# A change to a kernel

A Trainium2 kernel in raw Bass for eight cores. Each change is traced through the code before it is run; then its result is given, and at the end why.

## The inputs

From the reference program:

~~~python
kernel_name = 'mk_seq_postln_d1_jaxref_2048_bb01e1'
def setup_inputs(seed: int = 0):
    np.random.seed(seed)
    _w = jnp.asarray
    def _L0_attn_setup():
        import jax, jax.numpy as jnp
        import numpy as np
        D_MODEL = 2048
        N_HEADS = 16
        HEAD_DIM = D_MODEL // N_HEADS
        WINDOW = 256
        G = 16
        LN_EPS = 1e-05
        def _sparse_mask(T, dtype=jnp.float32):
            i = jnp.arange(T)[:, None]
            j = jnp.arange(T)[None, :]
            band = (j <= i) & (j >= i - WINDOW + 1)
            neg = jnp.array(-jnp.inf, dtype)
            mask = jnp.full((G + T, G + T), neg, dtype)
            mask = mask.at[:G, :].set(0.0)
            mask = mask.at[:, :G].set(0.0)
            mask = mask.at[G:, G:].set(jnp.where(band, jnp.array(0.0, dtype), neg))
            return mask
        key = jax.random.key(seed)
        ks = jax.random.split(key, 6)
        B, T, D = (2, 2048, D_MODEL)
        s = 1.0 / np.sqrt(D)
        return {'x': jax.random.normal(ks[0], (B, T, D), jnp.float32), 'global_tokens': jax.random.normal(ks[1], (1, G, D), jnp.float32) * 0.02, 'ln_scale': jnp.ones((D,), jnp.float32), 'ln_bias': jnp.zeros((D,), jnp.float32), 'Wq': jax.random.normal(ks[2], (D, D), jnp.float32) * s, 'Wk': jax.random.normal(ks[3], (D, D), jnp.float32) * s, 'Wv': jax.random.normal(ks[4], (D, D), jnp.float32) * s, 'Wo': jax.random.normal(ks[5], (D, D), jnp.float32) * s}
    _L0_attn_in = _L0_attn_setup()
    def _L0_ffn_setup():
        import jax, jax.numpy as jnp
        import numpy as np
        DIM = 2048
        HID = 5632
        ZERO_POINT = 128.0
        def _qlinear(x, wq, scale):
            W = (wq.astype(jnp.float32) - ZERO_POINT) * scale[:, None]
            return jnp.einsum('bsd,hd->bsh', x, W)
        key = jax.random.key(seed)
        ks = jax.random.split(key, 7)
        B, S = (4, 2048)
        sg = jax.random.uniform(ks[1], (HID,)) * (0.02 / np.sqrt(DIM)) + 0.0001
        su = jax.random.uniform(ks[3], (HID,)) * (0.02 / np.sqrt(DIM)) + 0.0001
        sd = jax.random.uniform(ks[5], (DIM,)) * (0.02 / np.sqrt(HID)) + 0.0001
        return {'x': jax.random.normal(ks[0], (B, S, DIM), dtype=jnp.float32), 'wq_gate': jax.random.randint(ks[2], (HID, DIM), 0, 256, dtype=jnp.int32), 's_gate': sg, 'wq_up': jax.random.randint(ks[4], (HID, DIM), 0, 256, dtype=jnp.int32), 's_up': su, 'wq_down': jax.random.randint(ks[6], (DIM, HID), 0, 256, dtype=jnp.int32), 's_down': sd}
    _L0_ffn_in = _L0_ffn_setup()
    _d = {
        "L0_attn_x": _L0_attn_in["x"],
        "L0_attn_global_tokens": _L0_attn_in["global_tokens"],
        "L0_attn_ln_scale": _L0_attn_in["ln_scale"],
        "L0_attn_ln_bias": _L0_attn_in["ln_bias"],
        "L0_attn_Wq": _L0_attn_in["Wq"],
        "L0_attn_Wk": _L0_attn_in["Wk"],
        "L0_attn_Wv": _L0_attn_in["Wv"],
        "L0_attn_Wo": _L0_attn_in["Wo"],
        "L0_ffn_wq_gate": _L0_ffn_in["wq_gate"],
        "L0_ffn_s_gate": _L0_ffn_in["s_gate"],
        "L0_ffn_wq_up": _L0_ffn_in["wq_up"],
        "L0_ffn_s_up": _L0_ffn_in["s_up"],
        "L0_ffn_wq_down": _L0_ffn_in["wq_down"],
        "L0_ffn_s_down": _L0_ffn_in["s_down"],
    }
    _x0 = _d["L0_attn_x"]
    _d["L0_attn_x"] = jax.random.normal(jax.random.fold_in(jax.random.key(seed), 1), (8, 2048, 2048), dtype=_x0.dtype)
    del _x0
    return _d
~~~

## The kernel

This version passes the check below. Parts that the changes do not touch are left out, as marked.

~~~python
import numpy as np
import ml_dtypes
import concourse.bass as bass
import concourse.mybir as mybir
from concourse.bass_utils import run_bass_kernel_spmd
F32 = mybir.dt.float32
BF16 = mybir.dt.bfloat16
I32 = mybir.dt.int32
AX = mybir.AxisListType
AF = mybir.ActivationFunctionType
ALU = mybir.AluOpType
bfdt = ml_dtypes.bfloat16
D = 2048
T = 2048
NH = 16
HD = 128
G = 16
HID = 5632
NHB = HID // 128
NCK = NHB // 4
WIN = 256
NT = T // 128
NB = T // 512
ND = D // 128
EPS = 1e-5
QSCALE = float(HD) ** -0.5
NEG = -1.0e30
KB = 1024
SW = 400
class Sem:
    def __init__(self, nc, name):
        self.g = nc.semaphore(name)
        self.h = self.g.__enter__()
        self.n = 0
    @property
    def tok(self):
        return (self, self.n)
class Queues:
    def __init__(self, done):
        self.done = done
        self.q = {w: [] for w in ("pe", "dve", "act", "sp", "pool")}
        self.seen = {}
    def _need(self, who, toks):
        need = []
        for tk in toks:
            if tk is not None and tk[1] > self.seen.get((who, tk[0]), 0):
                self.seen[(who, tk[0])] = tk[1]
                need.append(tk)
        return need
    def op(self, who, fn, *toks, inc=True):
        need = self._need(who, toks)
        sem = self.done[who] if inc else None
        if sem is not None:
            sem.n += 1
        self.q[who].append((need, fn, sem, 1))
        return (sem, sem.n) if sem is not None else None
    def dma(self, who, sem, out, in_, *toks):
        need = self._need(who, toks)
        sem.n += 16
        self.q[who].append((need, lambda e: e.dma_start(out=out, in_=in_), sem, 16))
        return (sem, sem.n)
    def wait(self, who, *toks):
        self.q[who].append((self._need(who, toks), None, None, 0))
    def emit(self, blk):
        for who, put in (("pe", blk.tensor), ("dve", blk.vector), ("act", blk.scalar),
                         ("sp", blk.sync), ("pool", blk.gpsimd)):
            def body(e, items=self.q[who]):
                for need, fn, sem, k in items:
                    for s, n in need:
                        e.wait_ge(s.h, n)
                    if fn is not None:
                        ins = fn(e)
                        if sem is not None:
                            ins.then_inc(sem.h, k)
            put(body)
def build_nc():
    nc = bass.Bass("TRN2", target_bir_lowering=False)
    x_in = nc.dram_tensor("x", [T, D], F32, kind="ExternalInput").ap()
    g_in = nc.dram_tensor("g", [128, ND * G], F32, kind="ExternalInput").ap()
    lnw_in = nc.dram_tensor("lnw", [128, ND], F32, kind="ExternalInput").ap()
    lnb_in = nc.dram_tensor("lnb", [128, ND], F32, kind="ExternalInput").ap()
    wq_in = nc.dram_tensor("wq", [NH, 128, D], F32, kind="ExternalInput").ap()
    wk_in = nc.dram_tensor("wk", [NH, 128, D], F32, kind="ExternalInput").ap()
    wv_in = nc.dram_tensor("wv", [NH // 2, 128, ND * 256], F32, kind="ExternalInput").ap()
    wo_in = nc.dram_tensor("wo", [4, 128, ND * 512], F32, kind="ExternalInput").ap()
    wg_in = nc.dram_tensor("wg", [NHB, 128, D], I32, kind="ExternalInput").ap()
    wu_in = nc.dram_tensor("wu", [NHB, 128, D], I32, kind="ExternalInput").ap()
    wd_in = nc.dram_tensor("wd", [4, NCK, 128, 2048], I32, kind="ExternalInput").ap()
    sg_in = nc.dram_tensor("sgv", [128, NHB], F32, kind="ExternalInput").ap()
    su_in = nc.dram_tensor("suv", [128, NHB], F32, kind="ExternalInput").ap()
    sd_in = nc.dram_tensor("sdv", [128, D], F32, kind="ExternalInput").ap()
    id_in = nc.dram_tensor("ident", [128, 128], BF16, kind="ExternalInput").ap()
    mk_in = nc.dram_tensor("mask", [128, 256], F32, kind="ExternalInput").ap()
    out_dram = nc.dram_tensor("out", [T, D], F32, kind="ExternalOutput").ap()
    r2_dram = nc.dram_tensor("r2sp", [T, D], F32, kind="Internal").ap()
    ao_dram = nc.dram_tensor("aosp", [NH, 128, T], BF16, kind="Internal").ap()
    v2_dram = nc.dram_tensor("v2sp", [4, 8, 128, 512], F32, kind="Internal").ap()
    def sems(name, n):
        return [Sem(nc, "%s%d" % (name, i)) for i in range(n)]
    s_c = sems("s_c", 4)
    s_g = Sem(nc, "s_g")
    s_sd = Sem(nc, "s_sd")
    s_x = sems("s_x", 4)
    s_wqk = sems("s_wqk", 4)
    s_wv = Sem(nc, "s_wv")
    s_ao = sems("s_ao", 2)
    s_wos = sems("s_wos", 4)
    s_aob = sems("s_aob", 4)
    s_xr = sems("s_xr", 2)
    s_r2s = sems("s_r2s", 2)
    s_gu = sems("s_gu", 3)
    s_wd = sems("s_wd", 10)
    s_v2s = sems("s_v2s", 8)
    s_v2l = sems("s_v2l", 2)
    s_r2l = sems("s_r2l", 2)
    s_r2b = sems("s_r2b", 8)
    s_out = sems("s_out", 2)
    Q = Queues({"pe": Sem(nc, "s_pe"), "dve": Sem(nc, "s_dve"), "act": Sem(nc, "s_act"),
                "sp": None, "pool": Sem(nc, "s_pool")})
    op, dma = Q.op, Q.dma
    from contextlib import ExitStack
    outer = ExitStack()
    def sba(name, cols, dt):
        return outer.enter_context(nc.sbuf_tensor(name, [128, cols], dt))
    ident = sba("identt", 128, BF16)
    lnw = sba("lnwt", ND, F32)
    lnb = sba("lnbt", ND, F32)
# ... lines 128 to 131 left out
    pb = [outer.enter_context(nc.psum_tensor("pb%d" % i, [128, 512], F32)) for i in range(8)]
    base = (nc.sbuf_base + 63) // 64 * 64
    def at(name, cols, dt, off):
        return nc.alloc_sbuf_tensor_at(name, [128, cols], dt, offset=base + off)
    X2, HM, GU, WD, TP, SD = 0, 64 * KB, 152 * KB, 176 * KB, 192 * KB, 196 * KB
    xnfm = at("xnfmt", ND * T, BF16, X2)
    xt = [at("xt%d" % i, D, F32, HM + 8 * KB * i) for i in range(4)]
    n1 = [at("n1t%d" % i, D, BF16, HM + 32 * KB + 4 * KB * i) for i in range(8)]
    wqk = [at("wqkt%d" % i, D, BF16, HM + 64 * KB + 4 * KB * i) for i in range(4)]
    wvt = at("wvt", ND * 256, BF16, WD + 8 * KB)
    qb = [at("qbt%d" % i, T, BF16, GU + (16 - 16 * i) * KB) for i in range(2)]
    kb = [at("kbt%d" % i, T, BF16, GU + (20 - 16 * i) * KB) for i in range(2)]
    vb = [at("vbt%d" % i, NT * 256, BF16, (WD, GU + 8 * KB)[i]) for i in range(2)]
    A0 = HM + 80 * KB
    sm = [at("smx%d" % i, SW, F32, A0 + 1600 * i) for i in range(3)]
    pt = [at("ptt%d" % i, 512, BF16, A0 + 4800 + 1024 * i) for i in range(3)]
    A1 = TP
    pn = [at("pnt%d" % i, 512, BF16, A1 + 1024 * i) for i in range(3)]
    aostg = [at("aostg%d" % i, 512, BF16, A1 + 3072 + 1024 * i) for i in range(2)]
    vg = [at("vgt%d" % i, 256, BF16, A1 + 5120 + 512 * i) for i in range(2)]
    kg = [at("kgt%d" % i, G, BF16, A1 + 6144 + 64 * i) for i in range(2)]
    rsum = [at("rsumt%d" % i, 4, F32, A1 + 6272 + 32 * i) for i in range(3)]
    mask = at("maskt", 256, F32, A1 + 6400)
    g_fm = at("g_fmt", ND * G, BF16, A1 + 7424)
    xn2 = [at("xn2t%d" % p, ND * 1024, BF16, X2 + 32 * KB * p) for p in range(2)]
    hmid = at("hmidt", NHB * 1024, BF16, HM)
    woT = at("woTt", 4 * ND * 512, BF16, HM)
    aob = [at("aobt%d" % i, NH * 256, BF16, o) for i, o in enumerate(
        (HM + 64 * KB, HM + 72 * KB, X2 + 56 * KB, HM + 80 * KB))]
    gut = [(at("wgt%d" % i, D, BF16, GU + 8 * KB * i),
            at("wut%d" % i, D, BF16, GU + 8 * KB * i + 4 * KB)) for i in range(3)]
    n2t = [at("n2t%d" % i, D, BF16, SD + 4 * KB * i) for i in range(2)]
    wdt = [at("wdt%d" % i, D, BF16, WD + 4 * KB * i) for i in range(4)]
    wdt += [at("wdx%d" % i, D, BF16, GU + 4 * KB * i) for i in range(6)]
    v1t = [at("v1t%d" % i, D, F32, WD + 8 * KB * i) for i in range(2)]
# ... lines 167 to 172 left out
    def stat_slot(i):
        o = i * 32
        return dict(st=smt[:, o:o + 24], ag=smt[:, o + 24:o + 26], mean=smt[:, o + 24:o + 25],
                    var=smt[:, o + 25:o + 26], sq=smt[:, o + 26:o + 27],
                    rstd=smt[:, o + 27:o + 28], blk=lambda k: smt[:, o + 6 * k:o + 6 * k + 6])
    def rstd_of(sl, *toks):
        t1 = op("dve", lambda e: e.bn_aggr(sl["ag"], sl["st"]), *toks)
        t2 = op("act", lambda e: e.activation(sl["sq"], sl["var"], AF.Sqrt,
                                              bias=epsv[:, 0:1]), t1)
        return op("dve", lambda e: e.reciprocal(sl["rstd"], sl["sq"]), t2)
    def rstd_exp_ln(sl, *toks):
        t1 = op("dve", lambda e: e.bn_aggr(sl["ag"], sl["st"]), *toks)
        t2 = op("act", lambda e: e.activation(sl["sq"], sl["var"], AF.Ln, bias=epsv[:, 0:1]), t1,
                t_eps)
        return op("act", lambda e: e.activation(sl["rstd"], sl["sq"], AF.Exp, scale=-0.5), t2)
    t_id = dma("act", s_c[0], ident[:, :], id_in[:, :])
    dma("act", s_c[1], lnw[:, :], lnw_in[:, :])
    t_ln = dma("act", s_c[1], lnb[:, :], lnb_in[:, :])
    t_mask = dma("act", s_c[2], mask[:, :], mk_in[:, :])
    t_eps = op("dve", lambda e: e.memset(epsv[:, :], EPS))
    for b in pn + vg:
        t_zero = op("dve", lambda e, b=b: e.memset(b[:, :], 0.0))
    t_x1 = {}
    t_n1 = {}
    t_n1free = {}
    t_wqk = {}
    t_wqkfree = {}
    t_wv = {}
    t_wvfree = {}
    def load_x1(tt):
        t_x1[tt] = dma("sp", s_x[tt % 4], xt[tt % 4][:, :], x_in[tt * 128:(tt + 1) * 128, :],
                       t_n1.get(tt - 4))
    def wslot(h, q):
        return 2 * (h % 2) + q
    def load_wqk(h, *toks):
        for q, src in ((0, wk_in), (1, wq_in)):
            s = wslot(h, q)
            t_wqk[(h, q)] = dma("pool", s_wqk[s], wqk[s][:, :], src[h],
                                t_wqkfree.get((h - 2, q)), *toks)
    def load_wv(j):
        t_wv[j] = dma("pool", s_wv, wvt[:, :], wv_in[j], t_wvfree.get(j - 1))
    for tt in range(4):
        load_x1(tt)
    t_g = dma("pool", s_g, g_fm[:, :], g_in[:, :])
    load_wqk(0, t_x1[2])
    load_wv(0)
    bfree = {}
    t_rstd1 = {}
    def ln1_stats(tt):
        sl = stat_slot(tt % 4)
        for e4 in range(4):
            t1 = op("dve", lambda e, e4=e4: e.bn_stats(
                sl["blk"](e4), xt[tt % 4][:, e4 * 512:(e4 + 1) * 512]), t_x1[tt])
        t_rstd1[tt] = rstd_exp_ln(sl, t1)
    def ln1_norm(tt):
        sl = stat_slot(tt % 4)
        t_n1[tt] = op("dve", lambda e: e.tensor_scalar(
            n1[tt % 8][:, :], xt[tt % 4][:, :], sl["mean"], sl["rstd"], ALU.subtract, ALU.mult),
            t_rstd1[tt], t_n1free.get(tt - 8))
        if tt + 4 < NT:
            load_x1(tt + 4)
    t_xn = {}
    trb = {k: pb[k][:, :].bitcast(BF16) for k in (2, 3, 4, 5, 6, 7)}
    def transposed(tiles, banks):
        n = len(tiles)
        per = 4 // n
        w = n * 128
        for g in range(ND // per):
            k, who = banks[g % len(banks)]
            def f(e, g=g, k=k):
                for m in range(per):
                    for i, tt in enumerate(tiles):
                        c = g * per + m
                        o = (m * n + i) * 128
                        ins = e.transpose(trb[k][:, o:o + 128],
                                          n1[tt % 8][:, c * 128:(c + 1) * 128], ident[:, :])
                return ins
            t1 = op("pe", f, t_id, *[t_n1[tt] for tt in tiles], bfree.get(k))
            for tt in tiles:
                t_n1free[tt] = t1
            for m in range(per):
                c = g * per + m
                dst = xnfm[:, c * T + tiles[0] * 128:c * T + tiles[0] * 128 + w]
                src = trb[k][:, m * w:(m + 1) * w]
                if who == "act":
                    t2 = op("act", lambda e, c=c, dst=dst, src=src: e.activation(
                        dst, src, AF.Identity, scale=lnw[:, c:c + 1], bias=lnb[:, c:c + 1]),
                        t1, t_ln)
                else:
                    t2 = op("dve", lambda e, c=c, dst=dst, src=src: e.tensor_scalar(
                        dst, src, lnw[:, c:c + 1], lnb[:, c:c + 1], ALU.mult, ALU.add), t1, t_ln)
            bfree[k] = t2
            t_xn.setdefault(tiles[0] // 4, {})[who] = t2
            yield 4
    t_kq = {}
    t_kg = {}
    t_v = {}
    t_vg = {}
    t_s = {}
    t_pv = {}
    npj = [0]
    def pj_bank():
        npj[0] += 1
        return (0, 1)[npj[0] % 2]
    def proj_kq(h, q, b):
        w = wqk[wslot(h, q)]
        bank = pj_bank()
        dst = (kb, qb)[q][h % 2]
        for dc in range(ND):
            t1 = op("pe", lambda e, dc=dc: e.matmul(
                pb[bank][:, :], w[:, dc * 128:(dc + 1) * 128],
                xnfm[:, dc * T + b * 512:dc * T + (b + 1) * 512],
                start=(dc == 0), stop=(dc == ND - 1)),
                t_wqk[(h, q)], *t_xn[b].values(), bfree.get(bank), inc=(dc == ND - 1))
            if dc < ND - 1:
                yield 2
        t_wqkfree[(h, q)] = t1
        bfree[bank] = t_kq[(h, q, b)] = op("act", lambda e: e.activation(
            dst[:, b * 512:(b + 1) * 512], pb[bank][:, :], AF.Copy,
            scale=QSCALE if q else 1.0), t1, t_s.get((h - 2, NT - 1)))
        yield 2
    def proj_kg(h):
        w = wqk[wslot(h, 0)]
        bank = pj_bank()
        def f(e):
            for dc in range(ND):
                ins = e.matmul(pb[bank][:, 0:G], w[:, dc * 128:(dc + 1) * 128],
                               g_fm[:, dc * G:(dc + 1) * G], start=(dc == 0), stop=(dc == ND - 1))
            return ins
        t1 = op("pe", f, t_wqk[(h, 0)], t_g, bfree.get(bank))
        bfree[bank] = t_kg[h] = op("act", lambda e: e.copy(kg[h % 2][:, :], pb[bank][:, 0:G]),
                                   t1, t_s.get((h - 2, NT - 1)))
        yield 2
    def proj_v(j, tt, who):
        bank = pj_bank()
        dst = vb[j % 2]
        for dc in range(ND):
            t1 = op("pe", lambda e, dc=dc: e.matmul(
                pb[bank][:, 0:256], xnfm[:, dc * T + tt * 128:dc * T + (tt + 1) * 128],
                wvt[:, dc * 256:(dc + 1) * 256], start=(dc == 0), stop=(dc == ND - 1)),
                t_wv[j], *t_xn[tt // 4].values(), bfree.get(bank), inc=(dc == ND - 1))
            if dc < ND - 1:
                yield 1
        t_wvfree[j] = t1
        out = dst[:, tt * 256:(tt + 1) * 256]
        if who == "act":
            t2 = op("act", lambda e: e.copy(out, pb[bank][:, 0:256]), t1,
                    t_pv.get((2 * j - 3, NT - 1)))
        else:
            t2 = op("dve", lambda e: e.tensor_copy(out, pb[bank][:, 0:256]), t1,
                    t_pv.get((2 * j - 3, NT - 1)))
        bfree[bank] = t_v[(j, tt)] = t2
        yield 1
    def proj_vg(j):
        bank = pj_bank()
        def f(e):
            for dc in range(ND):
                ins = e.matmul(pb[bank][0:G, 0:256], g_fm[:, dc * G:(dc + 1) * G],
                               wvt[:, dc * 256:(dc + 1) * 256], start=(dc == 0), stop=(dc == ND - 1))
            return ins
        t1 = op("pe", f, t_wv[j], t_g, bfree.get(bank))
        t_wvfree[j] = t1
        bfree[bank] = t_vg[j] = op("dve", lambda e: e.tensor_copy(vg[j % 2][0:G, :], pb[bank][0:G, 0:256]),
                                   t1, t_zero, t_pv.get((2 * j - 3, NT - 1)))
        yield 16
    t_exp = {}
    t_p = {}
    t_t = {}
    t_pt = {}
    t_ao = {}
    units = []
    def lo_of(t):
        return max(2 - t, 0) * 128
    def u_scores(u):
        h, t = units[u]
        lo, par, bank = lo_of(t), h % 2, 2 + u % 2
        def f(e):
            e.matmul(pb[bank][:, lo:384], qb[par][:, t * 128:(t + 1) * 128],
                     kb[par][:, (t - 2) * 128 + lo:(t + 1) * 128], start=True, stop=True)
            return e.matmul(pb[bank][:, 384:SW], qb[par][:, t * 128:(t + 1) * 128], kg[par][:, :],
                            start=True, stop=True)
        t1 = op("pe", f, t_kq[(h, 0, t // 4)], t_kq[(h, 1, t // 4)], t_kg[h], bfree.get(bank))
        t_s[(h, t)] = t1
        s, r = sm[u % 3], rsum[u % 3]
        if lo == 0:
            edge = pb[bank][:, :].rearrange("p (a k) -> p a k", a=2)[:, :, 0:128]
            mk = mask[:, :].rearrange("p (a k) -> p a k", a=2)
        else:
            edge = pb[bank][:, 256:384]
            mk = mask[:, 128:256]
        t2 = op("dve", lambda e: e.tensor_tensor(edge, edge, mk, ALU.add), t1, t_mask)
        t3 = op("dve", lambda e: e.tensor_reduce(r[:, 0:1], pb[bank][:, lo:SW], AX.X, ALU.max,
                                                 negate=True), t2, t_exp.get(u - 3))
        bfree[bank] = t_exp[u] = op("act", lambda e: e.activation(
            s[:, lo:SW], pb[bank][:, lo:SW], AF.Exp, bias=r[:, 0:1], scale=1.0,
            accum_out=r[:, 1:2]), t3, t_p.get(u - 3))
    def u_norm(u):
        h, t = units[u]
        lo = lo_of(t)
        s, r = sm[u % 3], rsum[u % 3]
        t1 = op("dve", lambda e: e.reciprocal(r[:, 2:3], r[:, 1:2]), t_exp[u])
        t_p[u] = op("dve", lambda e: e.tensor_scalar(
            pn[u % 3][:, lo:SW], s[:, lo:SW], r[:, 2:3], None, ALU.mult), t1, t_zero, t_t.get(u - 3))
    def u_trans(u):
        h, t = units[u]
        lo, k = lo_of(t), 4 if h == 0 else 4 + 2 * (u % 2)
        def f(e):
            for j in range(lo // 128, 4):
                ins = e.transpose(trb[k][:, j * 128:(j + 1) * 128],
                                  pn[u % 3][:, j * 128:(j + 1) * 128], ident[:, :])
            return ins
        t_t[u] = op("pe", f, t_p[u], bfree.get(k))
        bfree[k] = t_pt[u] = op("act", lambda e: e.copy(pt[u % 3][:, lo:512], trb[k][:, lo:512]),
                     t_t[u], t_pv.get(units[u - 3]) if u >= 3 else None)
    def u_pv(u):
        h, t = units[u]
        lo, j, o = lo_of(t), h // 2, (h % 2) * 128
        k = 5 if h == 0 else 5 + 2 * ((u // 4) % 2)
        def f(e):
            for c in range(lo // 128, 4):
                if c < 3:
                    kt = t - 2 + c
                    w = vb[j % 2][:, kt * 256 + o:kt * 256 + o + 128]
                else:
                    w = vg[j % 2][:, o:o + 128]
                ins = e.matmul(pb[k][:, (t % 4) * 128:(t % 4 + 1) * 128], w,
                               pt[u % 3][:, c * 128:(c + 1) * 128], start=(c == lo // 128), stop=(c == 3))
            return ins
        t_pv[(h, t)] = op("pe", f, t_pt[u], t_v[(j, t)], t_vg[j], bfree.get(k))
        if t % 4 == 3:
            b = (h * 4 + t // 4)
            bfree[k] = op("dve", lambda e: e.tensor_copy(aostg[b % 2][:, :], pb[k][:, :]),
                          t_pv[(h, t)], t_ao.get(b - 2))
            t_ao[b] = dma("sp", s_ao[b % 2], ao_dram[h][:, (t // 4) * 512:(t // 4 + 1) * 512],
                          aostg[b % 2][:, :], bfree[k])
    def draw(stream, weight):
        while weight > 0:
            w = next(stream, None)
            if w is None:
                return
            weight -= w
    def step(unit, stream, weight):
        u = None
        if unit is not None:
            units.append(unit)
            u = len(units) - 1
            u_scores(u)
            nstep[0] = u
        else:
            nstep[0] += 1
        n = nstep[0]
        if 0 <= n - 1 < len(units):
            u_norm(n - 1)
        draw(stream, weight / 3)
        if 0 <= n - 2 < len(units):
            u_trans(n - 2)
        draw(stream, weight / 3)
        if 0 <= n - 3 < len(units):
            u_pv(n - 3)
        draw(stream, weight / 3)
    nstep = [0]
    def chain(*gens):
        for g in gens:
            for w in g:
                yield w
    def weave(main, side, every):
        have = 0
        for w in main:
            have += w
            yield w
            if have >= every:
                have -= every
                x = next(side, None)
                if x is not None:
                    yield x
        for x in side:
            yield x
    def kq(h, b):
        return chain(proj_kq(h, 0, b), proj_kq(h, 1, b))
    def vt(j, tiles, who):
        return chain(*[proj_v(j, tt, who) for tt in tiles])
    BIG = 1 << 30
    AA = ((6, "act"), (7, "act"))
    AD = ((6, "act"), (7, "dve"))
    def run(*gens):
        draw(chain(*gens), BIG)
    def ln1_next():
        tt = lnq[0]
        lnq[0] += 1
        if tt + 1 < NT:
            ln1_stats(tt + 1)
        ln1_norm(tt)
    lnq = [0]
    ln1_stats(0)
    for tt in range(4):
        ln1_next()
        run(transposed([tt], AA))
    load_wqk(1, t_x1[6])
    ln1_next()
    run(proj_kg(0), kq(0, 0))
    ln1_next()
    run(proj_vg(0), vt(0, range(0, 2), "act"), transposed([4, 5], AD))
    ln1_next()
    run(vt(0, range(2, 4), "act"))
    ln1_next()
    run(transposed([6, 7], AD))
    ln1_next()
    run(kq(0, 1))
    ln1_next()
    st = weave(vt(0, range(4, 8), "act"), transposed([8, 9], AD), 8)
    run(st)
    ln1_next()
    run(proj_kg(1), kq(1, 0))
    ln1_next()
    st = weave(kq(1, 1), transposed([10, 11], AD), 8)
    for t in range(0, 4):
        step((0, t), st, 16)
    run(st)
    ln1_next()
    st = chain(kq(0, 2), vt(0, range(8, 12), "act"))
    for t in range(4, 6):
        step((0, t), st, 16)
    ln1_next()
    for t in range(6, 8):
        step((0, t), st, 16)
    run(weave(st, transposed([12, 13], AD), 8))
    ln1_next()
    ln1_next()
    st = weave(kq(1, 2), transposed([14, 15], AD), 8)
    for t in range(8, 12):
        step((0, t), st, 16)
    run(st)
    st = chain(kq(0, 3), vt(0, range(12, 16), "act"), kq(1, 3))
    draw(st, 96)
    for t in range(12, 16):
        step((0, t), st, 24)
    draw(st, BIG)
    t_xt_done = t_n1[NT - 1]
    t_n1_done = t_n1free[NT - 1]
    t_wo = [None] * 4
    def load_wo(i):
        sl, ch = i // 4, i % 4
        c0 = ch * ND * 128
        t_wo[sl] = dma("pool", s_wos[sl],
                       woT[:, sl * ND * 512 + c0:sl * ND * 512 + c0 + ND * 128],
                       wo_in[sl][:, c0:c0 + ND * 128], t_xt_done, t_n1_done)
# ... lines 519 to 521 left out
    AOB = (0, 1, 2, 3, 0, 1, 3, 0)
# ... lines 523 to 526 left out
    def load_aob(b):
        t_aob[b] = dma("sp", s_aob[AOB[b]],
                       aob[AOB[b]][:, :].rearrange("p (h k) -> p h k", h=NH),
                       ao_dram[:, :, b * 256:(b + 1) * 256].rearrange("h p k -> p h k"),
                       *[t_aofree[i] for i in range(b) if AOB[i] == AOB[b]], t_ao[4 * (NH - 1) + b // 2],
                       (t_proj_done if b else t_wqkfree[(NH - 2, 1)]),
                       *(t_attn if AOB[b] == 3 else ()))
    def load_x(tt):
        t_x[tt] = dma("sp", s_xr[tt % 2], v1t[tt % 2][:, :],
                      x_in[tt * 128:(tt + 1) * 128, :], t_r2.get(tt - 2),
                      t_wvfree[NH // 2 - 1], t_pv[(NH - 3, NT - 1)])
    order = iter([(h, t) for h in range(1, NH) for t in range(NT)])
    for h in range(2, NH):
        j = h // 2
        for b in range(NB):
            v = []
            if h == 2:
                v = [vt(1, range(4 * b, 4 * b + 4), "dve")]
            elif h % 2 == 0:
                v = [vt(j, range(8 + 2 * b, 10 + 2 * b), "dve")]
            elif j + 1 < NH // 2:
                v = [vt(j + 1, range(2 * b, 2 * b + 2), "dve")]
            head = [proj_kg(h)] if b == 0 else []
            if b == 0:
                gens = head + [kq(h, b)] + v
            else:
                gens = head + v + [kq(h, b)]
            if h == 2 and b == 0:
                gens.append(proj_vg(1))
            if h % 2 == 1 and j + 1 < NH // 2 and b == NB - 1:
                gens.append(proj_vg(j + 1))
            weight = 64 + (64 if h == 2 else 32 if v else 0)
            st = chain(*gens)
            i = (h - 2) * NB + b
            n = 5 if i % 4 == 1 and i < 48 else 4
            draw(st, 12)
            for _ in range(n):
                step(next(order), st, (weight - 12) / n)
            if h == NH - 1 and b == 2:
                load_aob(0)
                load_x(0)
                load_x(1)
            draw(st, BIG)
            if i % 3 == 2 and i // 3 < 16:
                load_wo(i // 3)
        if h % 2 == 0 and j + 1 < NH // 2:
            load_wv(j + 1)
        if h + 2 < NH:
            load_wqk(h + 2)
    t_proj_done = (Q.done["pe"], Q.done["pe"].n)
    t_sd = [None]
    t_gul = {}
    t_guw = {}
# ... lines 580 to 583 left out
    def load_gu(p, hb, *toks):
        s = hb % 3
        dma("pool", s_gu[s], gut[s][0][:, :], wg_in[hb], t_attn[0], *toks)
        t_gul[(p, hb)] = dma("pool", s_gu[s], gut[s][1][:, :], wu_in[hb])
    def center(tile, *toks):
        return op("dve", lambda e: e.tensor_scalar(tile[:, :], tile[:, :], -128.0, None,
                                                   ALU.add), *toks)
    def center_gu(p, hb):
        center(gut[hb % 3][0], t_gul[(p, hb)])
        t_guw[(p, hb)] = center(gut[hb % 3][1])
    t_n2 = {}
    t_n2free = {}
    t_xn2 = {}
    trv = [trb[6], trb[7]]
    def transpose_quarter(tt, b):
        p, tl = tt // 8, tt % 8
        bank = 6 + b % 2
        def f(e):
            for k in range(4):
                c = 4 * b + k
                ins = e.transpose(trv[bank - 6][:, k * 128:(k + 1) * 128],
                                  n2t[tt % 2][:, c * 128:(c + 1) * 128], ident[:, :])
            return ins
        t1 = op("pe", f, t_n2[tt], bfree.get(bank))
        t_n2free[tt] = t1
        dst = xn2[p][:, :].rearrange("p (c k) -> p c k", c=ND)
        bfree[bank] = t_xn2[tt] = op("act", lambda e: e.copy(
            dst[:, 4 * b:4 * b + 4, tl * 128:(tl + 1) * 128],
            trv[bank - 6][:, 0:512].rearrange("p (c k) -> p c k", c=4)), t1)
    def wo_tile(tt):
# ... lines 614 to 616 left out
        for e4 in range(4):
            bank = e4 % (2 if tt == 0 else 4)
            for hc in range(NH):
                t1 = op("pe", lambda e, e4=e4, bank=bank, hc=hc: e.matmul(
                    pb[bank][:, :],
                    aob[AOB[b]][:, hc * 256 + half * 128:hc * 256 + half * 128 + 128],
# ... lines 623 to 676 left out
                def f(e, gu=gu, bank=bank, tc=tc):
                    for dc in range(ND):
                        ins = e.matmul(pb[bank][:, :], w[gu][:, dc * 128:(dc + 1) * 128],
                                       xn2[p][:, dc * 1024 + tc * 512:dc * 1024 + tc * 512 + 512],
                                       start=(dc == 0), stop=(dc == ND - 1))
                    return ins
# ... lines 683 to 701 left out
    def gate_up(p, hook):
        for hb in range(NHB):
            hook(hb)
            gate_up_block(p, hb)
# ... lines 706 to 708 left out
    def nwd(p):
        return 4 if p == 0 else 10
    def load_wd(p, k, *toks):
        b = k % nwd(p)
        t_wdl[(p, k)] = dma("pool", s_wd[b], wdt[b][:, :], wd_in[k // NCK, k % NCK], *toks)
    def center_wd(p, k):
        t_wdw[(p, k)] = center(wdt[k % nwd(p)], t_wdl[(p, k)])
    def down_mm(p, k, ti, first, last, *toks):
        def f(e):
            for j in range(4):
                hb = (k % NCK) * 4 + j
                ins = e.matmul(pb[ti][:, :],
                               hmid[:, hb * 1024 + ti * 128:hb * 1024 + (ti + 1) * 128],
                               wdt[k % nwd(p)][:, j * 512:(j + 1) * 512],
                               start=(first and j == 0), stop=(last and j == 3))
            return ins
        return op("pe", f, t_wdw[(p, k)], *toks)
    def after_chunk(p, k, t1, tail_hook):
        t_dn[(p, k)] = t1
        n = nwd(p)
        if k + n < 4 * NCK:
            load_wd(p, k + n, t1)
        tail_hook(k)
        if k + 2 < 4 * NCK:
            center_wd(p, k + 2)
# ... lines 734 to 752 left out
    def ln3_load(ti):
        s = ti % 2
        last = [t_v2s[(e, j)] for e in range(3, 4) for j in range(8)] if ti < 2 else []
        a = dma("sp", s_v2l[s], v2at[s][:, :].rearrange("p (e k) -> p e k", e=4),
                v2_dram[:, ti].rearrange("e p k -> p e k"),
                t_v2s[(0, ti)], t_v2s[(1, ti)], t_v2s[(2, ti)], t_v2s[(3, ti)],
                t_lnst.get(ti - 2), *last)
        b = dma("sp", s_r2l[s], r2at[s][:, :], r2_dram[ti * 128:(ti + 1) * 128, :],
                t_r2[ti], t_lnst.get(ti - 2))
        t_lnld[ti] = (a, b)
# ... lines 763 to 766 left out
        t1 = op("dve", lambda e: e.tensor_tensor(v[:, :], v[:, :], r2at[s][:, :], ALU.add),
                *t_lnld[ti])
# ... lines 769 to 783 left out
        def evac(e4, ti, t1):
            s = ti % 2
            vs = v2bt[ti][:, e4 * 512:(e4 + 1) * 512]
            bfree[ti] = op("dve", lambda e: e.tensor_tensor(
                silt[s][:, :], pb[ti][:, :], sd_bc[:, e4 * 512:(e4 + 1) * 512], ALU.mult),
                t1, sil_free.get(s))
            who = "pool" if e4 < 3 else "dve"
            t_add[ti] = sil_free[s] = op(who, lambda e: e.tensor_tensor(vs, vs, silt[s][:, :], ALU.add),
                                         bfree[ti], t_res[ti])
        def stats(e4, ti):
            sl = stat_slot(ti)
            t_st[ti] = op("dve", lambda e: e.bn_stats(
                sl["blk"](e4), v2bt[ti][:, e4 * 512:(e4 + 1) * 512]), t_add[ti])
        def finish_tile(ti):
            sl = stat_slot(ti)
            v = v2bt[ti]
            t3 = rstd_of(sl, t_st[ti])
            n = 4 if ti == 7 else 1
            w = D // n
            for q in range(n):
                part = v[:, q * w:(q + 1) * w]
                t4 = op("dve", lambda e, part=part: e.tensor_scalar(
                    part, part, sl["mean"], sl["rstd"], ALU.subtract, ALU.mult), t3)
                dma(("sp", "act")[q % 2], s_out[(ti + q) % 2],
                    out_dram[(8 + ti) * 128:(9 + ti) * 128, q * w:(q + 1) * w], part, t4)
# ... lines 809 to 830 left out
    def hook_a(hb):
        if hb == 1:
            for b in range(4):
                transpose_quarter(NT - 1, b)
            t_sd[0] = dma("sp", s_sd, sd_bc[:, :], sd_in[:, :], t_n2free[NT - 1], t_n2free[NT - 2])
        if hb == NHB - 1:
            for k in range(4):
                load_wd(0, k, t_r2[NT - 1], t_r2[NT - 2])
            center_wd(0, 0)
            center_wd(0, 1)
    gate_up(0, hook_a)
    def hook_d(k):
        if k == 4 * NCK - 10:
            for hb in range(3):
                load_gu(1, hb, t_gu[(0, NHB - 1)])
        if k == 4 * NCK - 3:
            center_gu(1, 0)
            center_gu(1, 1)
# ... lines 849 to 851 left out
    def hook_b(hb):
        if hb >= 3 and hb % 5 == 3 and hb // 5 < 8:
            ti = hb // 5
            ln3_tile(ti)
            if ti + 2 < 8:
                ln3_load(ti + 2)
        if hb == NHB - 1:
            for k in range(4):
                load_wd(1, k, t_dn[(0, 4 * NCK - 1)])
# ... lines 861 to 871 left out
def host_prepare(L0_attn_x, L0_attn_global_tokens, L0_attn_ln_scale, L0_attn_ln_bias,
                 L0_attn_Wq, L0_attn_Wk, L0_attn_Wv, L0_attn_Wo,
                 L0_ffn_wq_gate, L0_ffn_s_gate, L0_ffn_wq_up, L0_ffn_s_up,
                 L0_ffn_wq_down, L0_ffn_s_down):
    ac = np.ascontiguousarray
    x = np.asarray(L0_attn_x, dtype=np.float32)
    g = ac(np.asarray(L0_attn_global_tokens, np.float32).reshape(G, ND, 128)
           .transpose(2, 1, 0).reshape(128, ND * G))
    lnw = ac(np.asarray(L0_attn_ln_scale, np.float32).reshape(ND, 128).T)
    lnb = ac(np.asarray(L0_attn_ln_bias, np.float32).reshape(ND, 128).T)
    def warr(w, nslice, csz):
        return ac(np.asarray(w, np.float32).T.reshape(ND, 128, nslice, csz)
                  .transpose(2, 1, 0, 3).reshape(nslice, 128, ND * csz))
    def warr_i(w, nslice, csz):
        return ac(np.asarray(w, np.int32).T.reshape(ND, 128, nslice, csz)
                  .transpose(2, 1, 0, 3).reshape(nslice, 128, ND * csz).astype(np.int32))
    wq = warr(L0_attn_Wq, NH, HD)
    wk = warr(L0_attn_Wk, NH, HD)
    wv = warr(L0_attn_Wv, NH // 2, 256)
    wo = warr(L0_attn_Wo, 4, 512)
    wg = warr_i(L0_ffn_wq_gate, NHB, 128)
    wu = warr_i(L0_ffn_wq_up, NHB, 128)
    wd = ac(np.asarray(L0_ffn_wq_down, np.int32).T.reshape(NCK, 4, 128, 4, 512)
            .transpose(3, 0, 2, 1, 4).reshape(4, NCK, 128, 2048))
    sg = ac(np.asarray(L0_ffn_s_gate, np.float32).reshape(NHB, 128).T)
    su = ac(np.asarray(L0_ffn_s_up, np.float32).reshape(NHB, 128).T)
    sd = ac(np.broadcast_to(np.asarray(L0_ffn_s_down, np.float32).reshape(1, D), (128, D)))
    ident = np.eye(128, dtype=bfdt)
    row = np.arange(128)[:, None]
    col = np.arange(128)[None, :]
    mask = np.concatenate([np.where(col > row, 0.0, NEG), np.where(col <= row, 0.0, NEG)],
                          axis=1).astype(np.float32)
    shared = dict(g=g, lnw=lnw, lnb=lnb, wq=wq, wk=wk, wv=wv, wo=wo,
                  wg=wg, wu=wu, wd=wd, sgv=sg, suv=su, sdv=sd,
                  ident=ident, mask=mask)
    in_maps = []
    for core in range(8):
        m = dict(shared)
        m["x"] = ac(x[core])
        in_maps.append(m)
    return in_maps
_NC_CACHE = {}
def kernel(**inputs):
    in_maps = host_prepare(**inputs)
    if "nc" not in _NC_CACHE:
        _NC_CACHE["nc"] = build_nc()
    nc = _NC_CACHE["nc"]
    res = run_bass_kernel_spmd(nc, in_maps, core_ids=list(range(8)))
    out = np.stack([np.asarray(res.results[i]["out"]) for i in range(8)], axis=0)
    return out.astype(np.float32)
~~~

## The check

Each version is built for the chip and then run in the instruction-level simulator with its race detector on. The run must end, and the outputs must be finite and agree with the reference within bounds. A version can fail by a data race, a semaphore race, a deadlock, NaN or inf, wrong values, a read of memory that it has not written, or a refusal by the build. The simulator fills memory that was never written with NaN and refuses most reads of bytes that still belong to an earlier tile.

## Change 1, to the kernel above

~~~diff
--- before.py
+++ after.py
@@ -6,6 +6,7 @@
 F32 = mybir.dt.float32
 BF16 = mybir.dt.bfloat16
 I32 = mybir.dt.int32
+I16 = mybir.dt.int16
 AX = mybir.AxisListType
 AF = mybir.ActivationFunctionType
 ALU = mybir.AluOpType
@@ -91,13 +92,14 @@
     sd_in = nc.dram_tensor("sdv", [128, D], F32, kind="ExternalInput").ap()
     id_in = nc.dram_tensor("ident", [128, 128], BF16, kind="ExternalInput").ap()
     mk_in = nc.dram_tensor("mask", [128, 256], F32, kind="ExternalInput").ap()
+    ms_in = nc.dram_tensor("msplit", [128, 256], BF16, kind="ExternalInput").ap()
     out_dram = nc.dram_tensor("out", [T, D], F32, kind="ExternalOutput").ap()
     r2_dram = nc.dram_tensor("r2sp", [T, D], F32, kind="Internal").ap()
     ao_dram = nc.dram_tensor("aosp", [NH, 128, T], BF16, kind="Internal").ap()
     v2_dram = nc.dram_tensor("v2sp", [4, 8, 128, 512], F32, kind="Internal").ap()
     def sems(name, n):
         return [Sem(nc, "%s%d" % (name, i)) for i in range(n)]
-    s_c = sems("s_c", 4)
+    s_c = sems("s_c", 5)
     s_g = Sem(nc, "s_g")
     s_sd = Sem(nc, "s_sd")
     s_x = sems("s_x", 4)
@@ -146,9 +148,13 @@
     sm = [at("smx%d" % i, SW, F32, A0 + 1600 * i) for i in range(3)]
     pt = [at("ptt%d" % i, 512, BF16, A0 + 4800 + 1024 * i) for i in range(3)]
     A1 = TP
-    pn = [at("pnt%d" % i, 512, BF16, A1 + 1024 * i) for i in range(3)]
+    pn = [at("pnt%d" % i, 256, BF16, A1 + 512 * i) for i in range(3)]
+    pg = [at("pgt%d" % i, 128, BF16, A1 + 1536 + 256 * i) for i in range(2)]
+    zg = at("zgt", 256, BF16, A1 + 2048)
+    msplit = at("msplitt", 256, BF16, A1 + 2560)
     aostg = [at("aostg%d" % i, 512, BF16, A1 + 3072 + 1024 * i) for i in range(2)]
-    vg = [at("vgt%d" % i, 256, BF16, A1 + 5120 + 512 * i) for i in range(2)]
+    vg = [[at("vgt%d" % (4 * i + k), 256, BF16, A1 + 8192 + 512 * (4 * i + k)) for k in range(4)]
+          for i in range(2)]
     kg = [at("kgt%d" % i, G, BF16, A1 + 6144 + 64 * i) for i in range(2)]
     rsum = [at("rsumt%d" % i, 4, F32, A1 + 6272 + 32 * i) for i in range(3)]
     mask = at("maskt", 256, F32, A1 + 6400)
@@ -190,7 +196,8 @@
     t_ln = dma("act", s_c[1], lnb[:, :], lnb_in[:, :])
     t_mask = dma("act", s_c[2], mask[:, :], mk_in[:, :])
     t_eps = op("dve", lambda e: e.memset(epsv[:, :], EPS))
-    for b in pn + vg:
+    t_msplit = dma("act", s_c[4], msplit[:, :], ms_in[:, :])
+    for b in pg + pt + vg[0] + vg[1] + [zg]:
         t_zero = op("dve", lambda e, b=b: e.memset(b[:, :], 0.0))
     t_x1 = {}
     t_n1 = {}
@@ -323,18 +330,40 @@
                     t_pv.get((2 * j - 3, NT - 1)))
         bfree[bank] = t_v[(j, tt)] = t2
         yield 1
+    t_vgz = {}
     def proj_vg(j):
         bank = pj_bank()
         def f(e):
-            for dc in range(ND):
-                ins = e.matmul(pb[bank][0:G, 0:256], g_fm[:, dc * G:(dc + 1) * G],
-                               wvt[:, dc * 256:(dc + 1) * 256], start=(dc == 0), stop=(dc == ND - 1))
+            for i in range(2):
+                for dc in range(ND):
+                    ins = e.matmul(pb[bank][:, i * G:(i + 1) * G],
+                                   wvt[:, dc * 256 + i * 128:dc * 256 + (i + 1) * 128],
+                                   g_fm[:, dc * G:(dc + 1) * G], start=(dc == 0), stop=(dc == ND - 1))
             return ins
         t1 = op("pe", f, t_wv[j], t_g, bfree.get(bank))
         t_wvfree[j] = t1
-        bfree[bank] = t_vg[j] = op("dve", lambda e: e.tensor_copy(vg[j % 2][0:G, :], pb[bank][0:G, 0:256]),
-                                   t1, t_zero, t_pv.get((2 * j - 3, NT - 1)))
-        yield 16
+        z = zg[:, :].rearrange("p (i u k) -> p i u k", i=2, u=4)
+        for u in range(4):
+            t2 = op("act", lambda e, u=u: e.copy(
+                z[:, :, u, 0:G], pb[bank][:, 0:2 * G].rearrange("p (i k) -> p i k", i=2)),
+                t1, t_zero, t_vg.get(j - 1))
+        bfree[bank] = t_vgz[j] = t2
+        yield 4
+    def turn_vg(j):
+        bank = pj_bank()
+        dst = pb[bank][:, :].bitcast(BF16)
+        def f(e):
+            for i in range(2):
+                ins = e.transpose(dst[:, i * 128:(i + 1) * 128], zg[:, i * 128:(i + 1) * 128],
+                                  ident[:, :])
+            return ins
+        t1 = op("pe", f, t_vgz[j], bfree.get(bank))
+        for u in range(4):
+            t2 = op("act", lambda e, u=u: e.copy(
+                vg[j % 2][u][32 * u:32 * u + G, :], dst[32 * u:32 * u + G, 0:256]),
+                t1, t_zero, t_pv.get((2 * j - 3, NT - 1)))
+        bfree[bank] = t_vg[j] = t2
+        yield 1
     t_exp = {}
     t_p = {}
     t_t = {}
@@ -342,25 +371,26 @@
     t_ao = {}
     units = []
     def lo_of(t):
-        return max(2 - t, 0) * 128
+        return 256 if t == 0 else 128
     def u_scores(u):
         h, t = units[u]
         lo, par, bank = lo_of(t), h % 2, 2 + u % 2
+        s0 = max(2 - t, 0) * 128
         def f(e):
-            e.matmul(pb[bank][:, lo:384], qb[par][:, t * 128:(t + 1) * 128],
-                     kb[par][:, (t - 2) * 128 + lo:(t + 1) * 128], start=True, stop=True)
+            e.matmul(pb[bank][:, s0:384], qb[par][:, t * 128:(t + 1) * 128],
+                     kb[par][:, (t - 2) * 128 + s0:(t + 1) * 128], start=True, stop=True)
             return e.matmul(pb[bank][:, 384:SW], qb[par][:, t * 128:(t + 1) * 128], kg[par][:, :],
                             start=True, stop=True)
         t1 = op("pe", f, t_kq[(h, 0, t // 4)], t_kq[(h, 1, t // 4)], t_kg[h], bfree.get(bank))
         t_s[(h, t)] = t1
         s, r = sm[u % 3], rsum[u % 3]
-        if lo == 0:
-            edge = pb[bank][:, :].rearrange("p (a k) -> p a k", a=2)[:, :, 0:128]
-            mk = mask[:, :].rearrange("p (a k) -> p a k", a=2)
+        own = pb[bank][:, 256:384]
+        if t >= 2:
+            t2 = op("dve", lambda e: e.copy_predicated(
+                own, mask[:, 0:128].bitcast(I32), pb[bank][:, 0:128]), t1, t_mask)
         else:
-            edge = pb[bank][:, 256:384]
-            mk = mask[:, 128:256]
-        t2 = op("dve", lambda e: e.tensor_tensor(edge, edge, mk, ALU.add), t1, t_mask)
+            t2 = op("dve", lambda e: e.tensor_tensor(own, own, mask[:, 128:256], ALU.add),
+                    t1, t_mask)
         t3 = op("dve", lambda e: e.tensor_reduce(r[:, 0:1], pb[bank][:, lo:SW], AX.X, ALU.max,
                                                  negate=True), t2, t_exp.get(u - 3))
         bfree[bank] = t_exp[u] = op("act", lambda e: e.activation(
@@ -371,32 +401,49 @@
         lo = lo_of(t)
         s, r = sm[u % 3], rsum[u % 3]
         t1 = op("dve", lambda e: e.reciprocal(r[:, 2:3], r[:, 1:2]), t_exp[u])
+        op("dve", lambda e: e.tensor_scalar(
+            pn[u % 3][:, lo - 128:256], s[:, lo:384], r[:, 2:3], None, ALU.mult),
+            t1, t_t.get(u - 3))
         t_p[u] = op("dve", lambda e: e.tensor_scalar(
-            pn[u % 3][:, lo:SW], s[:, lo:SW], r[:, 2:3], None, ALU.mult), t1, t_zero, t_t.get(u - 3))
+            pg[u // 4 % 2][:, 32 * (u % 4):32 * (u % 4) + G], s[:, 384:SW], r[:, 2:3], None,
+            ALU.mult), t_zero, t_t.get(u // 4 * 4 - 5))
     def u_trans(u):
         h, t = units[u]
         lo, k = lo_of(t), 4 if h == 0 else 4 + 2 * (u % 2)
+        end = 384 if u % 4 == 3 else 256
+        p = pt[u % 3]
         def f(e):
-            for j in range(lo // 128, 4):
-                ins = e.transpose(trb[k][:, j * 128:(j + 1) * 128],
-                                  pn[u % 3][:, j * 128:(j + 1) * 128], ident[:, :])
+            ins = e.transpose(trb[k][:, 0:128], pn[u % 3][:, 128:256], ident[:, :])
+            if t > 0:
+                ins = e.transpose(trb[k][:, 128:256], pn[u % 3][:, 0:128], ident[:, :])
+            if end == 384:
+                ins = e.transpose(trb[k][:, 256:384], pg[u // 4 % 2][:, :], ident[:, :])
             return ins
+        free = t_pv.get(units[u - 3]) if u >= 3 else None
         t_t[u] = op("pe", f, t_p[u], bfree.get(k))
-        bfree[k] = t_pt[u] = op("act", lambda e: e.copy(pt[u % 3][:, lo:512], trb[k][:, lo:512]),
-                     t_t[u], t_pv.get(units[u - 3]) if u >= 3 else None)
+        t1 = op("dve", lambda e: e.copy_predicated(
+            p[:, 0:256].rearrange("p (a k) -> p a k", a=2),
+            msplit[:, :].rearrange("p (a k) -> p a k", a=2).bitcast(I16),
+            trb[k][:, 0:128].unsqueeze(1).broadcast_to([128, 2, 128])), t_t[u], free, t_msplit, t_zero)
+        if t > 0:
+            t1 = op("act", lambda e: e.copy(p[:, 256:end + 128], trb[k][:, 128:end]), t1, free)
+        bfree[k] = t_pt[u] = t1
     def u_pv(u):
         h, t = units[u]
-        lo, j, o = lo_of(t), h // 2, (h % 2) * 128
+        j, o = h // 2, (h % 2) * 128
         k = 5 if h == 0 else 5 + 2 * ((u // 4) % 2)
+        p = pt[u % 3]
         def f(e):
-            for c in range(lo // 128, 4):
-                if c < 3:
-                    kt = t - 2 + c
-                    w = vb[j % 2][:, kt * 256 + o:kt * 256 + o + 128]
-                else:
-                    w = vg[j % 2][:, o:o + 128]
-                ins = e.matmul(pb[k][:, (t % 4) * 128:(t % 4 + 1) * 128], w,
-                               pt[u % 3][:, c * 128:(c + 1) * 128], start=(c == lo // 128), stop=(c == 3))
+            ps = pb[k][:, (t % 4) * 128:(t % 4 + 1) * 128]
+            for kt, c in ((t - 2, 0), (t - 1, 2), (t, 1)):
+                if kt >= 0:
+                    ins = e.matmul(ps, vb[j % 2][:, kt * 256 + o:kt * 256 + o + 128],
+                                   p[:, c * 128:(c + 1) * 128],
+                                   start=(t % 4 == 0 and kt == max(t - 2, 0)), stop=False)
+            if t % 4 == 3:
+                for i in range(4):
+                    ins = e.matmul(pb[k][:, i * 128:(i + 1) * 128], vg[j % 2][i][:, o:o + 128],
+                                   p[:, 384:512], start=False, stop=(i == 3))
             return ins
         t_pv[(h, t)] = op("pe", f, t_pt[u], t_v[(j, t)], t_vg[j], bfree.get(k))
         if t % 4 == 3:
@@ -471,7 +518,7 @@
     ln1_next()
     run(proj_kg(0), kq(0, 0))
     ln1_next()
-    run(proj_vg(0), vt(0, range(0, 2), "act"), transposed([4, 5], AD))
+    run(proj_vg(0), vt(0, range(0, 2), "act"), turn_vg(0), transposed([4, 5], AD))
     ln1_next()
     run(vt(0, range(2, 4), "act"))
     ln1_next()
@@ -552,9 +599,9 @@
             else:
                 gens = head + v + [kq(h, b)]
             if h == 2 and b == 0:
-                gens.append(proj_vg(1))
+                gens = [proj_vg(1)] + gens[:-1] + [turn_vg(1)] + gens[-1:]
             if h % 2 == 1 and j + 1 < NH // 2 and b == NB - 1:
-                gens.append(proj_vg(j + 1))
+                gens = [proj_vg(j + 1)] + gens[:-1] + [turn_vg(j + 1)] + gens[-1:]
             weight = 64 + (64 if h == 2 else 32 if v else 0)
             st = chain(*gens)
             i = (h - 2) * NB + b
@@ -899,11 +946,13 @@
     ident = np.eye(128, dtype=bfdt)
     row = np.arange(128)[:, None]
     col = np.arange(128)[None, :]
-    mask = np.concatenate([np.where(col > row, 0.0, NEG), np.where(col <= row, 0.0, NEG)],
+    mask = np.concatenate([np.where(col > row, 1.0, 0.0), np.where(col <= row, 0.0, NEG)],
                           axis=1).astype(np.float32)
+    msplit = np.concatenate([np.where(col < row, 1.0, 0.0), np.where(col >= row, 1.0, 0.0)],
+                            axis=1).astype(bfdt)
     shared = dict(g=g, lnw=lnw, lnb=lnb, wq=wq, wk=wk, wv=wv, wo=wo,
                   wg=wg, wu=wu, wd=wd, sgv=sg, suv=su, sdv=sd,
-                  ident=ident, mask=mask)
+                  ident=ident, mask=mask, msplit=msplit)
     in_maps = []
     for core in range(8):
         m = dict(shared)
~~~

### Trace

1. The diff, hunk by hunk.
   - An `I16` name, a DRAM input `msplit` [128,256] BF16 and a fifth `s_c` semaphore are added.
   - Layout at A1 = 192 KB: `pn` becomes 3×512 B, and `pg`, `zg` and `msplit` are new. `vg` becomes 2×4 tiles at A1+8192.
   - A DMA of `msplit` is added. The memsets now cover `pg`, `pt`, all `vg` and `zg`, no longer `pn`.
   - `proj_vg` computes transposed global V into `zg`. `turn_vg` transposes it into four `vg` copies. Both use banks 0/1.
   - `u_scores` merges tile t-2 into the own tile with `copy_predicated`; `lo_of` is 128 or 256.
   - `u_norm` writes `pn` and `pg`. `u_trans` splits with `msplit` on DVE and copies the rest on ACT.
   - `u_pv` keeps one accumulation over four units of a bank, with global tokens at t%4==3.
   - `turn_vg` enters three schedules. The host changes `mask` and adds `msplit` to `shared`.

2. Layout in bytes from A1: `pn` 0–1536, `pg` 1536–2048, `zg` 2048–2560, `msplit` 2560–3072, `aostg` 3072–5120, `kg` 6144–6272, `rsum` 6272–6368, `mask` 6400–7424, `g_fm` 7424–7936, `vg` 8192–12288. None overlap. A1+12288 is 204 KB, exactly where `n2t[1]` already ended (SD+8 KB), so the top has not grown. `pt` is at A0+4800 to A0+7872, clear of `xt`, `n1` and `wqk`, so its early memset hits nothing live.

3. Can `n2t[1]` (SD+4096 = A1+8192) overwrite `vg` while attention still reads it? Its writer is in `wo_tile`, which is partly left out. `n2t[0]` already lay over `mask`, `kg`, `g_fm` and the old `vg`, so an attention fence is needed for it. Tile 1's result depends on matmuls of tile 1, and the Trainium skill's TensorE page says matmuls start and complete in program order. If those come after the last `u_pv`, the write is ordered. The fence itself is not printed; nothing printed contradicts it.

4. Score merge, t=5: `s0 = 0`, and the matmuls write columns 0–399. `copy_predicated(own, mask[:, 0:128].bitcast(I32), pb[bank][:, 0:128])` replaces own columns where col > row. The window needs i-j = 256 + r - c ≤ 255, that is c > r. Own needs c ≤ r. The halves are complementary, and tile t-1 is wholly inside the window. The reduce and exp over 128:400 read only written columns. At t=1, `s0=128` and `lo=128`; at t=0, `s0=256` and `lo=256`; both take the NEG addition with `mask[:, 128:256]`, which the host left as it was.

5. Is the operand set legal? The PSUM page of the Trainium skill allows a VectorE instruction one PSUM tensor input. Here the mask is SBUF, the data PSUM, and the fp32 output PSUM, so one input counts. In `u_trans` the data is bf16 PSUM (narrow reads are allowed) and the output is SBUF. The 1.0 patterns, 0x3F800000 and 0x3F80, are nonzero as integers. All start in quadrant 0.

6. `u_norm`: `pn[:, lo-128:256]` takes `s[:, lo:384]`: own lands in 128:256, tile t-1 in 0:128. At t=0 only 128:256 is written, and `if t > 0` guards the other transpose, so the dropped `pn` memset leaves no unwritten read. The `pg` write follows on the same DVE queue; its `r[:, 2:3]` was waited for by the preceding instruction through `t1`. Its token `t_p[u]` is the later count, so it covers the `pn` write also.

7. `pg` reuse: u=8 writes `pg[0]`, last read by the transpose at u=3; `u // 4 * 4 - 5` is 3. For u=11 it is also 3. For u=255 it is 247, the last unit of group 61, and group 63 uses the same slot. Units run 16 per head in order, h=0 in five pieces and then `order`, so u%4 equals t%4 throughout and `end == 384` never meets t=0.

8. `u_trans`: the transposed data has key on the partition and query on the column. Block 0 of `p` takes col < row, that is c > r, which belongs to tile t-2; block 1 takes col >= row, the own tile. Positions never selected stay zero from the `pt` memset, which `t_zero` orders. Could DVE and ACT read bank k together? The ACT copy waits on `t1`, the DVE token, so they are serial. Both wait on `free`, the PV of u-3. At t=0 the DVE token becomes `t_pt`, and `bfree[k]` too.

9. Copy extents: end=256 copies `trb[128:256]` to `p[256:384]`; end=384 copies `trb[128:384]` to `p[256:512]`. Block 2 is tile t-1 and block 3 the global part, matching `(t - 2, 0), (t - 1, 2), (t, 1)` and `p[:, 384:512]`.

10. Accumulation over one bank, t=4..7: the start flag is set at t=4, kt=2 only. That clears the bits of all 512 columns. Units 5–7 write their 128 columns with the flag off: the first matmul finds bits clear and overwrites, later ones add. At t=7 four matmuls with `vg[j % 2][i]` add to columns i·128. At t=0 the first executed kt is 0 and `max(t - 2, 0)` is 0, so a start exists. Does a stop missing on regions 0–2 matter? The PSUM page says the last flag has no effect on hardware. Could another group clear bank 5 or 7 in between? For h=0 transposes use 4, 6 and 7 while PV uses 5; for h≥1 transposes use 4 and 6, PV 5 and 7. The last `transposed` call (bank 7) is drawn before h=0 ends. The next start waits on the evacuation in `bfree`.

11. Global V: `pb[bank][:, i*G:(i+1)*G]` is lhsT Wv [128 d,128 out] with 16 token columns, giving [out, token]. Group i=0 is finished before i=1's start clears bits, and data stays. Four copies fill `z[:, :, u, 0:16]`; the gaps are memset zero. After `turn_vg`, rows 32u+k hold token k, and `vg[u]` keeps only rows 32u..32u+15. In `pg` transposed, rows 32i+k hold unit i's weights, so matmul i selects exactly unit i's queries. ACT partition starts are 0, 32, 64, 96.

12. Reuse there: `zg` for j waits `t_vg.get(j - 1)`, an ACT copy that followed the PE transposes of `zg`. `vg[j%2]` waits PV of head 2j-3, the last reader of j-2. For j=2, `turn_vg` is drawn at i=7, when 30 units of `order` are done; (1,15) is index 15, so its token exists. For j=7, at i=47, 200 units are done and the current head is 13, so head 14 has not begun and finds `t_vg[7]`.

13. Schedule edits: at h=2, b=0 the list becomes `proj_vg(1)`, `proj_kg`, kq, `turn_vg(1)`, v; at odd h, b=3, `proj_vg`, v, `turn_vg`, kq. `t_wvfree[j]` is later overwritten by the final V projections, so `load_wv` still waits on the true last read. The loading line for j=1 is left out, but v already needed it in that same iteration. `pj_bank` is called only at each generator's start and chained generators do not overlap, so banks 0/1 stay exclusive.

14. Deadlock: every wait names a token emitted earlier, so the queues admit generation order. `s_c[4]` has one DMA and one wait value of 16.

15. Weighing: no printed line yields a fault. The riskiest new access is the start-once accumulation in `u_pv`, closed by `start=(t % 4 == 0 and kt == max(t - 2, 0))` with the whole-bank clear. Residual risk lies in the unprinted `n2t` fence and in the builder's view of `copy_predicated` with a broadcast source. The forecast is a pass.

Verdict before the run: it passes the check (chance of passing: 82 in 100).

### Result

The version passed the check.

## Why change 1 passed

A near version failed with a semaphore race:

~~~text
SemaphoreRace: DVE (I-18360) waits for semaphore $102 s_c2 >= 16, which can be met by Activation (I-23433) (incremented it to 16) and also by Activation (I-23434) (incremented it to 32): on hardware the wait may pass after either.
~~~

From that version to this one:

~~~diff
--- before.py
+++ after.py
@@ -100,5 +100,5 @@
     def sems(name, n):
         return [Sem(nc, "%s%d" % (name, i)) for i in range(n)]
-    s_c = sems("s_c", 4)
+    s_c = sems("s_c", 5)
     s_g = Sem(nc, "s_g")
     s_sd = Sem(nc, "s_sd")
@@ -197,5 +197,5 @@
     t_mask = dma("act", s_c[2], mask[:, :], mk_in[:, :])
     t_eps = op("dve", lambda e: e.memset(epsv[:, :], EPS))
-    t_msplit = dma("act", s_c[2], msplit[:, :], ms_in[:, :])
+    t_msplit = dma("act", s_c[4], msplit[:, :], ms_in[:, :])
     for b in pg + pt + vg[0] + vg[1] + [zg]:
         t_zero = op("dve", lambda e, b=b: e.memset(b[:, :], 0.0))
@@ -440,9 +440,9 @@
                     ins = e.matmul(ps, vb[j % 2][:, kt * 256 + o:kt * 256 + o + 128],
                                    p[:, c * 128:(c + 1) * 128],
-                                   start=(kt == max(t - 2, 0)), stop=False)
+                                   start=(t % 4 == 0 and kt == max(t - 2, 0)), stop=False)
             if t % 4 == 3:
                 for i in range(4):
                     ins = e.matmul(pb[k][:, i * 128:(i + 1) * 128], vg[j % 2][i][:, o:o + 128],
-                                   p[:, 384:512], start=False, stop=True)
+                                   p[:, 384:512], start=False, stop=(i == 3))
             return ins
         t_pv[(h, t)] = op("pe", f, t_pt[u], t_v[(j, t)], t_vg[j], bfree.get(k))
@@ -600,7 +600,7 @@
                 gens = head + v + [kq(h, b)]
             if h == 2 and b == 0:
-                gens = [proj_vg(1)] + gens + [turn_vg(1)]
+                gens = [proj_vg(1)] + gens[:-1] + [turn_vg(1)] + gens[-1:]
             if h % 2 == 1 and j + 1 < NH // 2 and b == NB - 1:
-                gens = [proj_vg(j + 1)] + gens + [turn_vg(j + 1)]
+                gens = [proj_vg(j + 1)] + gens[:-1] + [turn_vg(j + 1)] + gens[-1:]
             weight = 64 + (64 if h == 2 else 32 if v else 0)
             st = chain(*gens)
~~~

The change adds another constant load on the ACT queue, next to `t_mask`. The fault that the near version's message reports is in the semaphore of that load.

`sem.n += 16` in `dma` gives each load the next count. DVE waits on `t_mask` (16) in `u_scores` and on `t_msplit` in `u_trans`. In the near version both loads used `s_c[2]`, so `t_mask` was 16 and `t_msplit` 32. The message says exactly that: DVE waits for `s_c2 >= 16`, which I-23433 or I-23434 can meet. The waiter I-18360 is likely the first masked add in `u_scores`; the message names no buffer.

The deciding rule is in the message and in the Trainium skill's DMA page: a DMA's 16 comes from engines that finish independently. With two DMAs in flight on one semaphore, increments of the second can fill the count before the first has fully landed. A mask read could then find bytes that have not arrived. On a chip this was not run.

Here `s_c = sems("s_c", 5)` and `dma("act", s_c[4], msplit...)` give the mask load and the `msplit` load a semaphore each, so the 16 waited for on either has one source. `s_c[1]` is still shared by `lnw` and `lnb`, but only the final `t_ln`, 32, is waited for, which needs both loads.

The trace in hindsight. The forecast was right. Step 14 decided it: "`s_c[4]` has one DMA and one wait value of 16", which is true and is what the near version lacked for the reported fault. Step 15's ranking of the `u_pv` accumulation as riskiest was also apt: the near version set the start flag at every unit, so by step 10's rule the start at the fourth unit would have cleared the bits of the first three, and the global matmuls would have overwritten their columns instead of adding. The message does not report that second fault, and the repair removes it too.

Step 2 is false in two extents. "`kg` 6144–6272": two 32-byte tiles at 6144 and 6208 end at 6240. "`rsum` 6272–6368": three 16-byte tiles at 6272, 6304 and 6336 end at 6352. Neither alters the no-overlap finding.

Step 3 rested on a fence in the left-out lines, and step 13 on a left-out load for j=1. The pass settles step 15's doubt about a broadcast `copy_predicated` source for the build and simulator; it does not settle the chip.

To carry over. When a change adds a DMA, check whether its semaphore already carries a DMA that is waited for at an intermediate count: give it its own semaphore, wait only for the full total, or order the new DMA after that wait or after the increments that the wait counts.
